# A change to a kernel

A Trainium2 kernel in Tile. Each change is traced through the code before it is run; then its result is given, and at the end why.

## The inputs

From the reference program:

~~~python
kernel_name = 'mk_gnn_preln_d1_gnn_r8_e6f850'
def setup_inputs(seed: int=0):
    np.random.seed(seed)
    _w = jnp.asarray
    def _rec_inputs():
        import jax
        import jax.numpy as jnp
        _gk = jax.random.key(seed)
        x = -0.000202 + 1 * jax.random.normal(jax.random.fold_in(_gk, 1), (12500, 128), jnp.float32)
        _s = jax.random.randint(jax.random.fold_in(_gk, 2), (200000,), 0, 12500, jnp.int32)
        _d = jax.random.randint(jax.random.fold_in(_gk, 3), (200000,), 0, 12500, jnp.int32)
        _loop = jnp.arange(12500, dtype=jnp.int32)
        src = jnp.concatenate([_s, _d, _loop])
        dst = jnp.concatenate([_d, _s, _loop])
        _o = jnp.argsort(dst, stable=True)
        src = src[_o]
        dst = dst[_o]
        edge_attr_20 = -8.62073e-06 + 0.999901 * jax.random.normal(jax.random.fold_in(_gk, 12), (412500, 20), jnp.float32)
        edge_weight = jax.random.uniform(jax.random.fold_in(_gk, 13), (412500,), jnp.float32, 0.0, 0.999999)
        return (x, src, dst, edge_attr_20, edge_weight)
    x, src, dst, edge_attr_20, edge_weight = _rec_inputs()
    def _L0_gnn_setup():
        import jax, jax.numpy as jnp
        import numpy as np
        N_ATOMS = 6250
        N_EDGES = 200000
        N_ATOM_BASIS = 128
        N_RBF = 20
        N_FILTERS = 128
        LOG2 = 0.6931471805599453
        def ssp(x):
            return jax.nn.softplus(x) - LOG2
        key = jax.random.key(seed)
        ks = jax.random.split(key, 16)
        x = jax.random.normal(ks[0], (N_ATOMS, N_ATOM_BASIS), dtype=jnp.float32)
        f_ij = jax.random.normal(ks[1], (N_EDGES, N_RBF), dtype=jnp.float32)
        rcut_ij = jax.random.uniform(ks[2], (N_EDGES,), dtype=jnp.float32)
        idx_i = jnp.sort(jax.random.randint(ks[3], (N_EDGES,), 0, N_ATOMS))
        idx_j = jax.random.randint(ks[4], (N_EDGES,), 0, N_ATOMS)
        s = lambda fi: 1.0 / np.sqrt(fi)
        W_in2f = jax.random.normal(ks[5], (N_ATOM_BASIS, N_FILTERS), dtype=jnp.float32) * s(N_ATOM_BASIS)
        W_f1 = jax.random.normal(ks[6], (N_RBF, N_FILTERS), dtype=jnp.float32) * s(N_RBF)
        b_f1 = jnp.zeros((N_FILTERS,), dtype=jnp.float32)
        W_f2 = jax.random.normal(ks[7], (N_FILTERS, N_FILTERS), dtype=jnp.float32) * s(N_FILTERS)
        b_f2 = jnp.zeros((N_FILTERS,), dtype=jnp.float32)
        W_o1 = jax.random.normal(ks[8], (N_FILTERS, N_ATOM_BASIS), dtype=jnp.float32) * s(N_FILTERS)
        b_o1 = jnp.zeros((N_ATOM_BASIS,), dtype=jnp.float32)
        W_o2 = jax.random.normal(ks[9], (N_ATOM_BASIS, N_ATOM_BASIS), dtype=jnp.float32) * s(N_ATOM_BASIS)
        b_o2 = jnp.zeros((N_ATOM_BASIS,), dtype=jnp.float32)
        return {'x': x, 'f_ij': f_ij, 'rcut_ij': rcut_ij, 'idx_i': idx_i, 'idx_j': idx_j, 'W_in2f': W_in2f, 'W_f1': W_f1, 'b_f1': b_f1, 'W_f2': W_f2, 'b_f2': b_f2, 'W_o1': W_o1, 'b_o1': b_o1, 'W_o2': W_o2, 'b_o2': b_o2}
    _L0_gnn_all = _L0_gnn_setup()
    _L0_gnn_in = {k: v for k, v in _L0_gnn_all.items() if k in ('W_in2f', 'W_f1', 'b_f1', 'W_f2', 'b_f2', 'W_o1', 'b_o1', 'W_o2', 'b_o2')}
    del _L0_gnn_all
    return {'x': x, 'src': src, 'dst': dst, 'edge_attr_20': edge_attr_20, 'edge_weight': edge_weight, 'L0_gnn_W_in2f': _L0_gnn_in['W_in2f'], 'L0_gnn_W_f1': _L0_gnn_in['W_f1'], 'L0_gnn_b_f1': _L0_gnn_in['b_f1'], 'L0_gnn_W_f2': _L0_gnn_in['W_f2'], 'L0_gnn_b_f2': _L0_gnn_in['b_f2'], 'L0_gnn_W_o1': _L0_gnn_in['W_o1'], 'L0_gnn_b_o1': _L0_gnn_in['b_o1'], 'L0_gnn_W_o2': _L0_gnn_in['W_o2'], 'L0_gnn_b_o2': _L0_gnn_in['b_o2']}
~~~

## The kernel

This version passes the check below. Parts that the changes do not touch are left out, as marked.

~~~python
from contextlib import ExitStack
import concourse.bass as bass
import concourse.tile as tile
from concourse import mybir
from concourse.ap import dram_disjoint_views
from concourse.masks import make_identity
from concourse._compat import with_exitstack
# ... lines 8 to 13 stand in the diff
PSUM = bass.MemoryType.PSUM
P = 128
TG = 16
# ... lines 17 to 23 stand in the diff
BG = 8
ZR = 8
ZN = 1
WR = 32
UT = 6
# ... lines 29 to 36 stand in the diff
def gnn_kernel(
    ctx: ExitStack,
# ... lines 39 to 56 left out
):
    nc = tc.nc
    N, D = x.shape
    NG, _, RBF, _ = f_t.shape
    NT = NG * TG
    assert D == P and src_t.shape == (P, NT)
    NTILE = ceil_div(N, P)
# ... lines 64 to 66 left out
    NBLK = NTILE
# ... lines 68 to 71 left out
    class Segment:
        def __init__(self, k):
# ... lines 74 to 77 left out
            self.b0 = max(0, own[0] - P // 2) // (P * BG) * BG
            self.b1 = min(NBLK, ceil_div(own[1] + P // 2, P * BG) * BG)
            mean = (SEGS[k] * TG * P - (own[1] - own[0])) / QT * P / N
            self.T = int(ceil_div(2 * (2 * mean + 4 * (2 * mean) ** 0.5), P))
            def low(m):
                return max(0, int(m - 5 * m ** 0.5)) // ZR * ZR
            self.low = low(mean)
            self.low_last = low(mean * (N % P or P) / P)
# ... lines 86 to 93 stand in the diff
            return (b * self.T + min(max(b - self.b0, 0), self.b1 - self.b0)) * P
    def sbuf(name, shape, dtype=F32):
        return const.tile(shape, dtype, name=name)
    def spread(t, n):
        return t[:, None, :].to_broadcast([t.shape[0], n, P])
    QN = QT * P
    NQ = ceil_div(N, QN)
    NC = NG * NCHUNK
    NPART = ceil_div(NC, P)
    WP = 3 * WR
# ... lines 104 to 111 left out
    ident = sbuf("ident", [P, P])
    eps = sbuf("eps", [P, 1])
    half = sbuf("half", [P, 1])
    win, wf1, wf2, wo1, wo2 = (sbuf(n, [P, P]) for n in ("win", "wf1", "wf2", "wo1", "wo2"))
# ... lines 116 to 118 left out
    before = sbuf("before", [P, P])
    spare = sbuf("spare", [P, 1])
    prow = sbuf("prow", [WP, 1])
    ones = sbuf("ones", [P, 1])
    flag = sbuf("flag", [1, 1], I32)
    after = sbuf("after", [P, P], F16)
    rest_of = sbuf("rest_of", [P, P], F16)
    turn = sbuf("turn", [P, NCHUNK, QT])
# ... lines 127 to 132 stand in the diff
    h3_t = [tc.dram_tile([r, 3 * P], BF16, name=f"h3_{i}") for i, (_, r) in enumerate(tables)]
    rel_d = tc.dram_tile([NC, CH], BF16, name="rel_d")
    sums = tc.dram_tile([SUMT * P, P], F32, name="sums")
    segs = [Segment(k) for k in range(len(SEGS))]
    ln = ctx.enter_context(tc.tile_pool(name="ln", bufs=2))
    state = ctx.enter_context(tc.tile_pool(name="state", bufs=1))
    early_room = state.tile([P, NTILE * P], F32, name="early_room", tag="agg")
    parts_c = [(c0, min(P, NC - c0)) for c0 in range(0, NC, P)]
# ... lines 141 to 150 left out
    def load_x(q):
        n = min(QT, NTILE - q * QT)
        full = min(n, N // P - q * QT)
        xb = ln.tile([P, QT, P], F32, name="xb")
# ... lines 155 to 164 left out
    def bounds(i, engine):
        h = heads[i]
        c0 = h.start
        while c0 < h.stop:
            t = table_of[c0]
            c1 = next((c for c in range(c0, h.stop) if table_of[c] != t), h.stop)
            engine.memset(base[:, c0:c1], float(tables[t][0]))
            engine.memset(last_w[:, c0:c1], float(tables[t][1] - WR))
            c0 = c1
            yield
    def shift(i):
# ... lines 176 to 181 left out
        nc.vector.tensor_reduce(bad[:, NFLAG - 1 - i:NFLAG - i], strays[:, h],
                                axis=mybir.AxisListType.X, op=ALU.max)
    def part_load(k):
        c0, n = parts_c[k]
# ... lines 186 to 191 left out
    def rel_store(k):
        c0, n = parts_c[k]
        nc.sync.dma_start(rel_d[c0:c0 + n, :], rel[:n, k, :])
    def ranges(psum):
        ends = ln.tile([P, 2, NPART], F32, name="ends", bufs=1)
        for i, op in enumerate((ALU.max, ALU.min)):
            for k in range(NPART):
                nc.vector.tensor_reduce(ends[:, i, k:k + 1], rel[:, k, :],
                                        axis=mybir.AxisListType.X, op=op)
                yield
        nc.vector.tensor_scalar(ends[:, 0, :], ends[:, 0, :], float(WR), None, op0=ALU.is_ge)
        nc.vector.tensor_scalar(ends[:, 1, :], ends[:, 1, :], 0.0, None, op0=ALU.is_lt)
        while quads:
# ... lines 205 to 211 stand in the diff
        early[0] = load_x(0)
# ... lines 213 to 220 stand in the diff
        nc.scalar.dma_start(bf2, b_f2[None, :].to_broadcast([P, P]))
        make_identity(nc, ident)
        for _ in bounds(0, nc.gpsimd):
# ... lines 224 to 244 left out
            nc.vector.memset(turn[:, :, t:t + 1], -1.0 if t % 2 else 1.0)
        nc.vector.tensor_scalar(prow_i, prow_i, 7, None, op0=ALU.logical_shift_right)
# ... lines 247 to 252 stand in the diff
        nc.tensor.matmul(b12, bf1.to_broadcast([P, P]), wf2, start=True, stop=True)
        nc.vector.tensor_add(bf12, b12, bf2)
    def late_loads():
        nc.sync.dma_start(wo1, w_o1)
        nc.sync.dma_start(wo2, w_o2)
        nc.sync.dma_start(bo1, b_o1[:, None])
# ... lines 259 to 269 stand in the diff
        if xb is None:
            xb = load_x(q)
            for _ in range(3):
                yield
        st = ln.tile([P, QT, 6], F32, name="st")
        mv = ln.tile([P, QT, 2], F32, name="mv")
        for i in range(n):
            nc.vector.bn_stats(st[:, i, :], xb[:, i, :])
# ... lines 278 to 282 left out
        ve = ln.tile([P, QT], F32, name="ve")
        nc.vector.tensor_scalar(ve[:, :n], mv[:, :n, 1], EPS, -0.5, op0=ALU.add, op1=ALU.mult)
        r2 = ln.tile([P, QT], F32, name="r2")
        nc.vector.tensor_mul(r2[:, :n], rs[:, :n], rs[:, :n])
        nc.vector.tensor_mul(r2[:, :n], r2[:, :n], ve[:, :n])
        nc.vector.scalar_tensor_tensor(rs[:, :n], r2[:, :n], 1.5, rs[:, :n],
                                       op0=ALU.add, op1=ALU.mult)
        for i in range(n):
# ... lines 291 to 310 stand in the diff
        for (b, rows), table in zip(tables, h3_t):
            lo = max(0, b - q * QN) // P
            hi = min(n, (b + rows - q * QN) // P)
            if lo < hi:
                r = q * QN + lo * P - b
                nc.sync.dma_start(
                    table[r:r + (hi - lo) * P, :].rearrange("(c p) f -> p c f", p=P),
                    hb[:, lo:hi, :, :].rearrange("p c k f -> p c (k f)"))
# ... lines 319 to 330 left out
        nc.scalar.activation(r, z, AF.Relu, bias=bias)
# ... lines 332 to 347 left out
    def x_load(xo, pieces):
        for p, cs, rows in pieces:
            nc.sync.dma_start(xo[:p, cs, :], x[rows, :].rearrange("(c p) f -> p c f", p=p))
    def x_bias(xo, pieces):
        for p, cs, rows in pieces:
            xi = xo[:p, cs, :]
            nc.vector.tensor_add(xi, xi, spread(bo2[:p, :], xi.shape[1]))
# ... lines 355 to 361 stand in the diff
        nc.tensor.matmul(z, wo1, sT, start=True, stop=True)
        a_n = quad.tile([P, 2, CH], F32, name="a_out", tag="a", bufs=2)[:, 0, :n * P]
        r_n = quad.tile([P, 2, CH], F32, name="r_out", tag="r", bufs=3)[:, 0, :n * P]
        nc.scalar.activation(a_n, z, AF.Abs, bias=bo1)
        softplus_logs(a_n)
        yield
        nc.vector.scalar_tensor_tensor(r_n, z, nbo1, a_n, op0=ALU.max, op1=ALU.add)
        yield
# ... lines 370 to 373 left out
        for p, cs, rows in pieces:
            xi = xo[:p, cs, :]
            nc.vector.tensor_add(xi, xi, v[:p, cs, :])
        yield
        for p, cs, rows in pieces:
            nc.sync.dma_start(out[rows, :].rearrange("(c p) f -> p c f", p=p), xo[:p, cs, :])
    def anyway(edge, quad, psum):
        none = edge.tile([P, SUMT // parts * P], F32, name="none", bufs=1)
        nc.vector.memset(none, 0.0)
        rows = sums[:, :].rearrange("(p a c) f -> a p (c f)", p=P, a=parts)
# ... lines 384 to 392 stand in the diff
                e = edge.tile([P, TG], I32, name=name)
                nc.sync.dma_start(e, t[:, bass.ds(g * TG, TG)])
                ends.append(e)
            rcut = edge.tile([P, TG], F32, name="rcut")
            nc.sync.dma_start(rcut, rcut_t[:, bass.ds(g * TG, TG)])
            src = edge.tile([P, TG], F32, name="src_f")
            nc.vector.tensor_copy(src, ends[0])
            a = edge.tile([P, NCHUNK, CH], F32, name="a")
# ... lines 401 to 408 stand in the diff
            other = edge.tile([P, TG], F32, name="other")
            row = edge.tile([P, TG], I32, name="row")
            for t in range(TG):
                c, i = divmod(t, QT)
                nodes = psum.tile([P, P], F32, name="nodes")
                nc.tensor.transpose(nodes, src[:, t:t + 1].to_broadcast([P, P]), ident)
                same = quad.tile([P, P], F32, name="same")
# ... lines 416 to 427 left out
                near = quad.tile([P, 3, P], BF16, name="near")
# ... lines 429 to 433 left out
                hg = quad.tile([P, P], F32, name="hg")
# ... lines 435 to 439 left out
                acc = psum.tile([P, P], F32, name="acc")
# ... lines 441 to 446 left out
        for t0 in range(0, NTILE, QT):
# ... lines 448 to 450 left out
            tps = psum.tile([P, QT, P], F32, name="t_out", tag="nodes")
            for i in range(n):
                nc.tensor.transpose(tps[:, i, :], o[:, i, :], ident)
            sT = quad.tile([P, QT, P], F32, name="sT")
            nc.scalar.activation(sT[:, :n, :], tps[:, :n, :], AF.Copy)
            z = psum.tile([P, 2, CH], F32, name="z_out", tag="z")[:, 0, :]
            for _ in finish(t0, n, sT[:, :n, :].rearrange("p c f -> p (c f)"), quad, psum, z):
                pass
# ... lines 459 to 470 stand in the diff
                half = seg.tiles(b) * P // 2
                v = seg.views[VIEWS][seg.row(b):seg.row(e), :].rearrange(
                    "(r c) f -> r (c f)", c=half)
                for q in range(0, 2 * (e - b), P):
                    n = min(P, 2 * (e - b) - q)
                    for r in range(low, half - low, ZN * ZR):
# ... lines 477 to 483 stand in the diff
                    put(b, e, seg.low)
            for b in range(full, NBLK):
                low = seg.low if b < NBLK - 1 else seg.low_last
                half = seg.tiles(b) * P // 2
                n = (half - 2 * low) // ZR
# ... lines 489 to 508 stand in the diff
                    cols = slice(g * TG, g * TG + w)
                    src_i = edge.tile([P, SB * TG], I32, name="src_i")
                    nc.sync.dma_start(src_i[:, :w], src_t[:, cols])
                    rcut = edge.tile([P, SB * TG], F32, name="rcut")
                    nc.sync.dma_start(rcut[:, :w], rcut_t[:, cols])
                    kept["cols"] = [w, src_i, rcut]
                self.cols = kept["cols"]
                self.at = slice(i % SB * TG, (i % SB + 1) * TG)
# ... lines 517 to 524 left out
            def rows(self, c):
# ... lines 526 to 528 left out
                at = k - heads[i].start
                self.near[c] = edge.tile([WP, P], BF16, name="near", bufs=8)
# ... lines 531 to 534 left out
            def columns(self):
                if len(self.cols) == 3:
                    w, src_i, _ = self.cols
                    part = edge.tile([P, SB * TG], I32, name="part")
# ... lines 539 to 562 left out
                    for t, half in ((1, -1.0), (2, 0.0)):
                        nc.vector.tensor_scalar(start_t[:, :, t], start_t[:, :, t], 0.5,
                                                seg.T * P / 2 + half, op0=ALU.mult, op1=ALU.add)
                    nc.vector.tensor_scalar(start_t[:, :, 3], row_t[:, 1, :, 3],
                                            seg.T * P - 1.0, None, op0=ALU.add)
                    self.cols += [blk, place, start]
# ... lines 569 to 579 stand in the diff
                nc.scalar.activation(a, z, AF.Abs, bias=bf1)
                nc.scalar.activation(a, a, AF.Exp, scale=-1.0)
                self.pair[c] = z, a
                nc.scalar.activation(a, a, AF.Ln, bias=half, scale=0.5)
            def hidden_end(self, c):
                z, a = self.pair[c]
                r = quad.tile([P, 2, CH], F32, name="r")
# ... lines 587 to 595 left out
            def rank(self, c):
                seg = self.seg
                if c == 0:
                    self.top = edge.tile([P, TG], F32, name="top")
                    self.slot = edge.tile([P, TG], I32, name="slot", bufs=4)
# ... lines 601 to 610 stand in the diff
            def rank_end(self, c):
                nc.vector.tensor_reduce(self.top[:, c * QT:(c + 1) * QT], free_v,
                                        axis=mybir.AxisListType.X, op=ALU.max)
                seg = self.seg
                if self.g * NCHUNK + c == seg.c1 - 1:
                    self.pass_on()
                    i = 6 * segs.index(seg)
                    used = self.used()
# ... lines 619 to 639 left out
            def used(self):
                used = state.tile([1, QT, NBLK], F32, name="used")
                nc.vector.tensor_copy(used.rearrange("p t b -> p (t b)"), free[0:1, :])
                return used
            def limit(self, k, op, bound, used):
                ext = state.tile([1, 1], F32, name="ext")
                nc.vector.tensor_reduce(ext, used, axis=mybir.AxisListType.XY,
                                        op=ALU.max if op == ALU.is_gt else ALU.min)
                nc.vector.tensor_scalar(bad[:, k:k + 1], ext, float(bound), None, op0=op)
            def window(self, c):
                at = quad.tile([WP, CH], BF16, name="at")
# ... lines 651 to 653 left out
            def bias(self, c):
# ... lines 655 to 659 left out
                else:
                    nc.scalar.activation(v, spread(bf12, QT), AF.Copy)
                return v
            def value(self, c, v):
                r = self.pair[c // 2 * 2][:, c % 2, :]
                for i in range(QT):
                    nc.tensor.matmul(v[:, i, :], r[:, i * P:(i + 1) * P], wf2,
                                     start=False, stop=True, skip_group_check=True)
# ... lines 668 to 676 stand in the diff
            def picked(self, c, ps):
                hg = quad.tile([P, QT, P], F32, name="hg", bufs=2)
                for i in range(QT):
                    j = c * QT + i
                    nc.scalar.activation(hg[:, i, :], ps[:, i, :], AF.Copy,
                                         scale=self.rcut[:, j:j + 1])
                return hg
            def message(self, c, v, hg):
                if c % 2 == 0:
                    kept["o"] = quad.tile([P, 2 * QT, RW], F32, name="o", bufs=4)
# ... lines 687 to 689 left out
                nc.vector.tensor_mul(o[:, :, :P], v, hg)
                views = self.seg.views
                for i in range(QT):
                    j = c * QT + i
                    put = nc.gpsimd.indirect_dma_start(
                        out=views[j % VIEWS],
                        out_offset=bass.IndirectOffsetOnAxis(ap=self.slot[:, j:j + 1], axis=0),
# ... lines 697 to 704 stand in the diff
                                                     mybir.DependencyReason.DATA),
                                reason="cleared slots")
        class Collect:
# ... lines 708 to 721 left out
            def load(self, u):
                if u >= len(self.units):
                    return
                b, nb, t0, nt = self.units[u]
# ... lines 726 to 733 left out
            def compare(self, u):
                _, nb, _, nt = self.units[u]
                n = nb * nt
                to = edge.tile([P, UT, P], F32, name="to", bufs=3)
# ... lines 738 to 741 left out
            def add(self, u):
                b0, nb, t0, nt = self.units[u]
                m, to = self.m.pop(u), self.to.pop(u)
                for j in range(nb * nt):
                    b, t = b0 + j // nt, t0 + j % nt
                    i = b % QT
                    if i == 0 and t == 0:
                        tag, bufs = self.banks[b // QT % len(self.banks)]
                        self.acc[b // QT] = psum.tile([P, QT, P], F32, name="acc", tag=tag,
                                                      bufs=bufs)
# ... lines 752 to 756 left out
            def ends(self, u):
                b0, nb, t0, nt = self.units[u]
                b = b0 + nb - 1
                return t0 + nt == self.seg.tiles(b) and (b % QT == QT - 1 or b == NBLK - 1)
            def keep(self):
                for b in self.done:
                    b0 = b // QT * QT
                    acc = self.acc.pop(b // QT)
                    if "agg" not in kept:
                        kept["agg"] = state.tile([P, NBLK, P], F32, name="agg")
                    sums_b = kept["agg"][:, b0:b + 1, :]
                    if self.seg is segs[0]:
                        nc.scalar.activation(sums_b, acc[:, :b + 1 - b0, :], AF.Copy)
                    else:
                        nc.vector.tensor_add(sums_b, sums_b, acc[:, :b + 1 - b0, :])
# ... lines 772 to 778 stand in the diff
        summed = []
        owed = []
        made = {}
        def part(name, upto, make):
            for j in range(made.get(name, -1) + 1, min(upto, NCH - 1) + 1):
                make(*of(j))
                made[name] = j
        def pairs(make):
            return lambda g, c: None if c % 2 else make(g, c)
        def rows(g, c):
            g.rows(c)
        def blocks(g, c):
            if c == 0:
                g.columns()
# ... lines 793 to 798 stand in the diff
            g.hidden_end(c)
        def window(g, c):
            g.window(c)
            ats[g.g * NCHUNK + c] = g.at_w
# ... lines 803 to 805 left out
        def ranks(j):
            if 0 <= j < NCH:
                g, c = of(j)
                g.rank(c)
                yield
                g.rank_end(c)
        tops, ps = [], {}
        def step(k, units=()):
# ... lines 814 to 819 stand in the diff
            if has(k):
                g, c = of(k)
                g.message(c, vs.pop(k), hgs.pop(k))
            for r in tops:
                for _ in r:
# ... lines 825 to 833 left out
            if has(k + 2):
                g, c = of(k + 2)
                ps[k + 2] = psum.tile([P, QT, P], F32, name="picked", tag="v", bufs=3)
# ... lines 837 to 845 left out
            ready = [ranks(j) for j in range(made["rank"] + 1, upto + 1)]
            made["rank"] = upto
            for r in ready[:-1]:
                for _ in r:
                    pass
            for r in ready[-1:]:
                next(r, None)
# ... lines 853 to 858 stand in the diff
                summed[:] = c, u
        zeros = {}
        units = {}
# ... lines 862 to 872 stand in the diff
            t0, i = due[j], j + 1
        at = [seg.c1 + 9 for seg in segs[:-1]]
        work = [sum(seg.tiles(b) for b in range(NBLK)) for seg in segs[:-1]]
        end = NCH + 6
        rate = {}
        while len(rate) < len(at):
            n = len(at) - len(rate)
# ... lines 880 to 884 left out
        todo = []
# ... lines 886 to 902 left out
        def x_ahead(homes):
            pending = []
            for q, xo in homes:
# ... lines 906 to 910 left out
                yield
                yield
                if len(pending) > 2:
                    x_bias(*pending.pop(0))
            for w in pending:
                yield
                x_bias(*w)
# ... lines 918 to 930 stand in the diff
                    yield q, as_quad(t.rearrange("p c k f -> p (c k f)")[:, :2 * CH].bitcast(F32))
        def late_homes():
# ... lines 933 to 945 stand in the diff
            part_load(1)
            late_loads()
            yield from bounds(1, nc.vector)
# ... lines 949 to 971 left out
        with tc.manual_schedule():
# ... lines 973 to 988 left out
            part("log", 0, hidden_log)
            next(ready, None)
            made["rank"] = 0
            next(h[0])
            part("rows", 1, rows)
            biases(psum)
            part("end", 0, hidden_end)
            bs[0] = groups[0].bias(0)
            group(1)
            aside = side()
# ... lines 999 to 1011 stand in the diff
                if k > NEXT - 3:
# ... lines 1013 to 1017 left out
            summed[0].add(summed[1])
# ... lines 1019 to 1063 left out
    with tc.If(missed > 0):
        with tc.tile_pool(name="any_e", bufs=2) as edge, tc.tile_pool(
            name="any_q", bufs=2
        ) as quad, tc.tile_pool(name="any_ps", bufs=1, space=PSUM) as psum:
            anyway(edge, quad, psum)
_WEIGHTS = ["W_in2f", "W_f1", "b_f1", "W_f2", "b_f2", "W_o1", "b_o1", "W_o2", "b_o2"]
def kernel(**inputs):
# ... lines 1071 to 1078 left out
    def padded(a, spread=0):
        more = np.arange(pad, dtype=a.dtype) * spread % x.shape[0]
# ... lines 1081 to 1084 left out
    f_t = np.pad(edge_attr, ((0, pad), (0, 0)))
    f_t = f_t.reshape(-1, NCHUNK, CH, n_rbf).transpose(0, 1, 3, 2)
# ... lines 1087 to 1097 left out
    args = [
        nc.dram_tensor(f"in_{k}", a.shape, mybir.dt.from_np(a.dtype), kind="ExternalInput").ap()
        for k, a in arrays.items()
    ]
    args.append(nc.dram_tensor("out_0", x.shape, F32, kind="ExternalOutput").ap())
# ... lines 1103 to 1106 left out
~~~

## The check

Each version is built for the chip and then run in the instruction-level simulator with its race detector on. The run must end, and the outputs must be finite and agree with the reference within bounds. A version can fail by a data race, a semaphore race, a deadlock, NaN or inf, wrong values, a read of memory that it has not written, or a refusal by the build. The simulator fills memory that was never written with NaN and refuses most reads of bytes that still belong to an earlier tile. Tile gives a tile its slot at its first write; tiles of one tag take their slots in the order in which the code first writes them, while other ready work may be reordered; a deadlock over slots is found when the kernel is built. The race detector takes semaphore waits and drains, with what follows from them, as order. Queue order serves between TensorE's matmuls and transposes, except in the row-tile case below; on another engine it does not order a compute instruction's write after an earlier compute instruction's read, whatever the distance. It also counts as data races, when nothing orders them, two engines on one PSUM bank and 32-partition quadrant, reads included; two matmuls from different row tiles of one tiling mode into one bank and quadrant; and two Pool instructions in which different Q7 cores both read or both write the same 16 partitions, the cores being counted from each operand's start partition. A wait on an engine's compute instruction covers its earlier compute instructions. Most reads of SBUF or PSUM bytes last written under another tensor's name are refused, padding included.

## Change 1, to the kernel above

~~~diff
--- before.py
+++ after.py
@@ -8,6 +8,7 @@
 F32 = mybir.dt.float32
 BF16 = mybir.dt.bfloat16
 F16 = mybir.dt.float16
+F32R = mybir.dt.float32r
 I32 = mybir.dt.int32
 AF = mybir.ActivationFunctionType
 ALU = mybir.AluOpType
@@ -17,7 +18,7 @@
 CH = 512
 NCHUNK = TG * P // CH
 QT = CH // P
-SEGS = (88, 40, 30, 14, 14, 8, 8)
+SEGS = (36,36,36,36,30,14,14)
 XK = 300
 RW = P + 1
 VIEWS = 16
@@ -29,8 +30,8 @@
 BIG = float(1 << 11)
 EPS = 1e-5
 FIRST = 64
-FILL = 16
 NEAR = 2 * P
+HALF = 64
 def ceil_div(a, b):
     return -(-a // b)
 @with_exitstack
@@ -86,8 +87,14 @@
             self.rows = self.row(NBLK)
             self.table = tc.dram_tile([self.rows, RW], F32, name=f"slots{k}")
             self.views = dram_disjoint_views(self.table[:, :], VIEWS + 1)
-            self.clears = []
-            self.cleared = self.c0 + (self.c1 - self.c0) // 2 if k == 0 else self.c0
+            def safe(more):
+                c = 0
+                while (c + 1) * each + 5 * ((c + 1) * each) ** 0.5 + more < self.low:
+                    c += 1
+                return c
+            each = CH / QT * P / N
+            self.clears = [], []
+            self.cleared = [self.c0, self.c0] if k else [safe(P / QT), safe(0)]
         def tiles(self, b):
             return self.T + (self.b0 <= b < self.b1)
         def row(self, b):
@@ -127,6 +134,9 @@
     places = sbuf("places", [P, P])
     bf12 = sbuf("bf12", [P, P])
     zero = sbuf("zero", [P, ZR * RW])
+    FP = HALF + 2 * RBF
+    whl = sbuf("whl", [FP, 2, P], F32R)
+    minus = sbuf("minus", [FP, 1])
     bad = sbuf("bad", [1, NFLAG])
     none = sbuf("none", [P, 3 * P], BF16)
     h3 = tc.dram_tile([NTILE * P, 3 * P], BF16, name="h3")
@@ -205,7 +215,7 @@
             yield
         worst = ln.tile([P, 1], F32, name="worst_rel", bufs=1)
         nc.vector.tensor_reduce(worst, ends, axis=mybir.AxisListType.XY, op=ALU.max)
-        nbad = psum.tile([P, QT, P], F32, name="nbad", tag="acc")[:1, 0, :1]
+        nbad = room_ps[0][:1, 2, :1]
         nc.tensor.matmul(nbad, worst, ones, start=True, stop=True)
         nc.vector.tensor_copy(bad[:, NFLAG - 3:NFLAG - 2], nbad)
     def constants():
@@ -213,8 +223,10 @@
         part_load(0)
         first_load(0)
         nc.sync.dma_start(win, w_in2f)
-        for j in range(NCHUNK):
-            nc.sync.dma_start(wf1[32 * j:32 * j + RBF, :], w_f1)
+        for i in range(2):
+            for h in range(2):
+                r = HALF * h + RBF * i
+                nc.sync.dma_start(wf1[r:r + RBF, :], w_f1)
         nc.scalar.preload_act_table_set("natural_log_exp_and_others")
         nc.scalar.dma_start(bf1, b_f1[:, None])
         nc.scalar.dma_start(wf2, w_f2)
@@ -247,6 +259,14 @@
         nc.vector.tensor_copy(prow, prow_i)
         nc.vector.scalar_tensor_tensor(after, ident, BIG, after, op0=ALU.mult, op1=ALU.add)
         nc.vector.tensor_scalar(rest_of, after, -1.0, 1.0, op0=ALU.mult, op1=ALU.add)
+    def weights():
+        for r in (0, HALF):
+            w = slice(r, r + 2 * RBF)
+            nc.scalar.activation(whl[w, 0, :], wf1[w, :], AF.Copy)
+            nc.vector.tensor_sub(whl[w, 1, :], wf1[w, :], whl[w, 0, :].bitcast(F32))
+        low = ident[:FP, :].rearrange("p (h r) -> p h r", r=HALF)[:, :, RBF:2 * RBF]
+        nc.vector.tensor_reduce(minus, low, axis=mybir.AxisListType.XY, op=ALU.add)
+        nc.vector.tensor_scalar(minus, minus, -1.0, None, op0=ALU.mult)
     def biases(psum):
         nc.vector.tensor_scalar(nbf1, bf1, -1.0, None, op0=ALU.mult)
         b12 = psum.tile([P, QT, P], F32, name="b12", tag="acc")[:, 0, :]
@@ -259,11 +279,12 @@
         nc.sync.dma_start(bo2, b_o2[None, :].to_broadcast([P, P]))
     def late_biases(psum):
         nc.vector.tensor_scalar(nbo1, bo1, -1.0, None, op0=ALU.mult)
-        b12 = psum.tile([P, QT, P], F32, name="b12_out", tag="acc")[:, 0, :]
+        b12 = room_ps[0][:, 2, :]
         nc.tensor.matmul(b12, bo1.to_broadcast([P, P]), wo2, start=True, stop=True)
         nc.vector.tensor_add(bo2, b12, bo2)
     early = {}
     quads = []
+    room_ps = []
     def make_h(q, psum):
         n = min(QT, NTILE - q * QT)
         xb = early.pop(q, None)
@@ -291,20 +312,31 @@
             nc.vector.tensor_scalar(xb[:, i, :], xb[:, i, :], mv[:, i, 0:1], rs[:, i:i + 1],
                                     op0=ALU.subtract, op1=ALU.mult)
         yield
-        xps = psum.tile([P, QT, P], F32, name="xps", tag="acc")
-        for i in range(n):
-            nc.tensor.transpose(xps[:, i, :], xb[:, i, :], ident)
         xT = ln.tile([P, QT, P], F32, name="xT")
-        nc.scalar.activation(xT[:, :n, :], xps[:, :n, :], AF.Relu)
-        yield
-        hps = psum.tile([P, QT, P], F32, name="hps", tag="acc")
-        for i in range(n):
-            nc.tensor.matmul(hps[:, i, :], xT[:, i, :], win, start=True, stop=True)
+        left = ln.tile([P, QT, P], F32, name="left")
         hb = ln.tile([P, QT, 3, P], BF16, name="hb")
-        nc.scalar.activation(hb[:, :n, 0, :], hps[:, :n, :], AF.Copy)
-        yield
-        left = ln.tile([P, QT, P], F32, name="left")
-        nc.vector.tensor_sub(left[:, :n, :], hps[:, :n, :], hb[:, :n, 0, :])
+        if q < 2:
+            halves = [slice(0, n)]
+        else:
+            halves = [slice(i, min(i + 2, n)) for i in range(0, n, 2)]
+        def ps(name, w):
+            if q < 2:
+                return psum.tile([P, QT, P], F32, name=name, tag="acc")
+            return room_ps[0][:, :w.stop - w.start, :]
+        for w in halves:
+            xps = ps("xps", w)
+            for i in range(w.start, w.stop):
+                nc.tensor.transpose(xps[:, i - w.start, :], xb[:, i, :], ident)
+            nc.scalar.activation(xT[:, w, :], xps[:, :w.stop - w.start, :], AF.Relu)
+            yield
+        for w in halves:
+            hps = ps("hps", w)
+            for i in range(w.start, w.stop):
+                nc.tensor.matmul(hps[:, i - w.start, :], xT[:, i, :], win, start=True, stop=True)
+            nc.scalar.activation(left[:, w, :], hps[:, :w.stop - w.start, :], AF.Copy)
+            nc.scalar.activation(hb[:, w, 0, :], left[:, w, :], AF.Copy)
+            yield
+        nc.vector.tensor_sub(left[:, :n, :], left[:, :n, :], hb[:, :n, 0, :])
         nc.scalar.activation(hb[:, :n, 1, :], left[:, :n, :], AF.Copy)
         yield
         nc.vector.tensor_sub(hb[:, :n, 2, :], left[:, :n, :], hb[:, :n, 1, :])
@@ -355,7 +387,7 @@
     def finish(t0, n, sT, quad, psum, z, xo=None, bank=("v", 3)):
         pieces = x_pieces(t0, n)
         if xo is None:
-            xo = quad.tile([P, QT, P], F32, name="xo", bufs=6)
+            xo = quad.tile([P, QT, P], F32, name="xo", bufs=4)
             x_load(xo, pieces)
             x_bias(xo, pieces)
         z = z[:, :n * P]
@@ -384,9 +416,10 @@
         for a in range(parts):
             nc.sync.dma_start(rows[a], none)
         with tc.For_i(0, NG, 1) as g:
-            f = edge.tile([P, CH], F32, name="f")
+            f = edge.tile([P, 2, CH], F32, name="f")
             for j in range(NCHUNK):
-                nc.sync.dma_start(f[32 * j:32 * j + RBF, :],
+                r = HALF * (j % 2)
+                nc.sync.dma_start(f[r:r + RBF, j // 2, :],
                                   f_t[bass.ds(g, 1), j].rearrange("b k n -> k (b n)"))
             ends = []
             for name, t in (("src", src_t), ("dst", dst_t)):
@@ -401,8 +434,8 @@
             r = edge.tile([P, NCHUNK, CH], F32, name="r")
             for c in range(NCHUNK):
                 z = psum.tile([P, 2, CH], F32, name="z")[:, 0, :]
-                nc.tensor.matmul(z, wf1[32 * c:32 * c + RBF, :], f[32 * c:32 * c + RBF, :],
-                                 start=True, stop=True)
+                w = slice(HALF * (c % 2), HALF * (c % 2) + RBF)
+                nc.tensor.matmul(z, wf1[w, :], f[w, c // 2, :], start=True, stop=True)
                 softplus_parts(a[:, c, :], r[:, c, :], z, bf1)
             softplus_end(a, r)
             count = edge.tile([P, TG], F32, name="count")
@@ -459,12 +492,14 @@
     with tc.tile_pool(name="edge", bufs=2) as edge, tc.tile_pool(
         name="quad", bufs=3
     ) as quad, tc.tile_pool(name="psum", bufs=1, space=PSUM) as psum, tc.tile_pool(name="state_ps", bufs=1, space=PSUM) as state_ps:
-        NB = 2
         SB = 8
         kept = {}
+        fts = [state.tile([P, 2, CH], F32, name=f"f{i}") for i in range(2)]
         free = state_ps.tile([P, CH], F32, name="free")[:, :QB]
         free_v = free.rearrange("p (t b) -> p t b", b=NBLK)
-        count_ps = state_ps.tile([P, P], F32, name="count_ps")
+        bank = state_ps.tile([P, QT, P], F32, name="count_ps")
+        count_ps = bank[:, 0, :]
+        room_ps.append(bank[:, 1:, :])
         def clear(seg):
             todo = []
             def put(b, e, low):
@@ -477,7 +512,8 @@
                         w = min(ZN * ZR, half - low - r)
                         todo.append((
                             v[q:q + n, r * RW:(r + w) * RW].rearrange("r (k f) -> r k f", f=ZR * RW),
-                            zero[:n, None, :].to_broadcast([n, w // ZR, ZR * RW])))
+                            zero[:n, None, :].to_broadcast([n, w // ZR, ZR * RW]),
+                            int(b != seg.b0)))
             full = (NBLK - 1) // BG * BG
             for b, e in ((0, seg.b0), (seg.b0, min(seg.b1, full)), (seg.b1, full)):
                 if b < e:
@@ -489,20 +525,15 @@
                 for r in range(2):
                     r0 = seg.row(b) + r * half + low
                     todo.append((seg.views[VIEWS][r0:r0 + n * ZR, :]
-                                 .rearrange("(q c) f -> q (c f)", c=ZR), zero[:n, :]))
+                                 .rearrange("(q c) f -> q (c f)", c=ZR), zero[:n, :], 1))
             return todo
         class Group:
             def __init__(self, g):
                 self.g = g
                 self.seg = next(s for s in segs if s.g0 * NCHUNK <= g * NCHUNK < s.c1)
                 self.n = min(NCHUNK, NCH - g * NCHUNK)
-                if g % NB == 0:
-                    f = edge.tile([P, NB, CH], F32, name="f")
-                    for j in range(NCHUNK):
-                        nc.sync.dma_start(f[32 * j:32 * j + RBF, :, :],
-                                          f_t[g:g + NB, j].rearrange("b k n -> k b n"))
-                    kept["f"] = f
-                self.f = kept["f"][:, g % NB, :]
+                if g < 2:
+                    self.load_f()
                 i = g - self.seg.g0
                 if i % SB == 0:
                     w = min(SB, ceil_div(self.seg.c1, NCHUNK) - g) * TG
@@ -569,11 +600,41 @@
                 self.rcut, self.blk, self.place, self.start = (t[:, self.at] for t in self.cols[2:])
             def hidden(self, c):
                 z = psum.tile([P, 2, CH], F32, name="z")
-                for k in range(2):
-                    rows = slice(32 * (c + k), 32 * (c + k) + RBF)
-                    nc.tensor.matmul(z[:, k, :], wf1[rows, :], self.f[rows, :],
-                                     start=True, stop=True)
+                if self.g < 2:
+                    for k in range(2):
+                        rows = slice(HALF * k, HALF * k + RBF)
+                        nc.tensor.matmul(z[:, k, :], wf1[rows, :], self.f[rows, c // 2, :],
+                                         start=True, stop=True)
+                else:
+                    fs = self.fs.pop(c)
+                    for i in range(2):
+                        for k in range(2):
+                            rows = slice(HALF * k, HALF * k + 2 * RBF)
+                            nc.tensor.matmul(z[:, k, :], whl[rows, i, :], fs[rows, :],
+                                             start=i == 0, stop=i == 1)
                 self.pair[c] = z
+            def load_f(self):
+                self.f = fts[self.g % 2]
+                if self.g in (2, 3):
+                    nc.vector.memset(self.f[32:HALF], 0.0)
+                f = f_t[self.g].rearrange("(q h) k n -> h k q n", h=2)
+                for i in range(1 + (self.g > 1)):
+                    for h in range(2):
+                        r = HALF * h + RBF * i
+                        nc.sync.dma_start(self.f[r:r + RBF, :, :], f[h])
+                self.fh, self.fs = {}, {}
+            def split(self, c):
+                if self.g > 1:
+                    fh = quad.tile([FP, CH], F32R, name="fh", bufs=1)
+                    nc.scalar.activation(fh, self.f[:FP, c // 2, :], AF.Copy)
+                    self.fh[c] = fh
+            def split_end(self, c):
+                if self.g > 1:
+                    fs = quad.tile([FP, CH], F32R, name="fs", bufs=2)
+                    nc.vector.scalar_tensor_tensor(fs, self.fh.pop(c).bitcast(F32), minus,
+                                                   self.f[:FP, c // 2, :],
+                                                   op0=ALU.mult, op1=ALU.add)
+                    self.fs[c] = fs
             def hidden_log(self, c):
                 z = self.pair[c]
                 a = quad.tile([P, 2, CH], F32, name="a", bufs=2)
@@ -601,10 +662,17 @@
                 k = self.g * NCHUNK + c
                 if k > seg.c0:
                     self.pass_on()
-                if k == seg.cleared and k > seg.c0:
+                for i, at in enumerate(seg.cleared):
+                    if k != at or k == seg.c0:
+                        continue
                     used = self.used()
-                    self.limit(6 * len(segs), ALU.is_gt, seg.low, used[:, :, :NBLK - 1])
-                    self.limit(6 * len(segs) + 1, ALU.is_gt, seg.low_last, used[:, :, NBLK - 1:])
+                    if i == 0:
+                        self.limit(6 * len(segs), ALU.is_gt, seg.low, used[:, :, :seg.b1])
+                    else:
+                        self.limit(6 * len(segs) + 1, ALU.is_gt, seg.low,
+                                   used[:, :, seg.b1:NBLK - 1])
+                        self.limit(6 * len(segs) + 2, ALU.is_gt, seg.low_last,
+                                   used[:, :, NBLK - 1:])
                 nc.tensor.matmul(free, after, self.inb[c], start=k == seg.c0, stop=False,
                                  skip_group_check=True)
                 kept["inb"] = self.inb[c]
@@ -668,9 +736,6 @@
                 return v
             def pick(self, c, at, ps):
                 near = self.near.pop(c)
-                if self.seg is segs[0]:
-                    for _ in range(FILL):
-                        nc.tensor.matmul(ps[:, 0, :], at[:, :P], near, start=True, stop=True)
                 for i in range(QT):
                     nc.tensor.matmul(ps[:, i, :], at[:, i * P:(i + 1) * P], near,
                                      start=i == 0, stop=i == QT - 1, skip_group_check=True)
@@ -697,8 +762,10 @@
                         in_=o[:, i, :],
                         in_offset=None,
                     )
-                    if i == 0 and self.g * NCHUNK + c == self.seg.cleared:
-                        for name in self.seg.clears:
+                    due = [self.seg.clears[w] for w, d in enumerate(self.seg.cleared)
+                           if i == 0 and self.g * NCHUNK + c == d]
+                    for names in due:
+                        for name in names:
                             tc.add_manual_dep(
                                 put.ins, name,
                                 mybir.DependencyInfo(mybir.DependencyClass.Sync,
@@ -772,7 +839,7 @@
                 self.done = []
         groups = {}
         NEXT = table_of.index(1) - 1
-        LG, LW, LR, LZ = 12, 6, 6, 4
+        LG, LF, LW, LR, LZ = 12, 8, 6, 6, 4
         def of(k):
             return groups[k // NCHUNK], k % NCHUNK
         hgs, ats, vs, bs = {}, {}, {}, {}
@@ -793,6 +860,13 @@
             g.blocks(c)
         def hidden(g, c):
             g.hidden(c)
+        def filters(g, c):
+            if c == 0 and g.g >= 2:
+                g.load_f()
+        def split(g, c):
+            g.split(c)
+        def split_end(g, c):
+            g.split_end(c)
         def hidden_log(g, c):
             g.hidden_log(c)
         def hidden_end(g, c):
@@ -814,6 +888,7 @@
             def has(j):
                 return 0 <= j < NCH
             group((k + LG) // NCHUNK)
+            part("filters", k + LF, filters)
             part("rows", min(k + LW, 2 * k + 3, NEXT if k < NEXT - 3 else NCH), rows)
             for c, u in units:
                 c.load(u + AHEAD)
@@ -853,6 +928,8 @@
                 tops.append(r)
             part("log", min(k + LZ - 1, made["hidden"]), pairs(hidden_log))
             part("hidden", k + LZ, pairs(hidden))
+            part("split_end", min(k + LZ + 1, made.get("split", -1)), pairs(split_end))
+            part("split", k + LZ + 2, pairs(split))
             for c, u in units:
                 if summed:
                     summed[0].add(summed[1])
@@ -862,11 +939,13 @@
         collects = [Collect(seg) for seg in segs]
         AHEAD = 3
         clears = [(seg, d) for seg in segs for d in clear(seg)]
-        due = [seg.cleared - 20 if seg is segs[0] else seg.c0 - 10 for seg in segs]
-        todo = [sum(seg is s for s, _ in clears) for seg in segs]
+        jobs = [(segs[0], 0), *((seg, 1) for seg in segs)]
+        due = [seg.cleared[i] - 12 + 2 * (seg is not segs[0]) for seg, i in jobs]
+        todo = [sum(seg is s and (d[2] == i or s is not segs[0]) for s, d in clears)
+                for seg, i in jobs]
         t0, i = 0, 0
-        while i < len(segs):
-            j = max(range(i, len(segs)), key=lambda j: sum(todo[i:j + 1]) / (due[j] - t0))
+        while i < len(jobs):
+            j = max(range(i, len(jobs)), key=lambda j: sum(todo[i:j + 1]) / (due[j] - t0))
             n = sum(todo[i:j + 1])
             for m in range(n):
                 zeros.setdefault(t0 + m * (due[j] - t0) // n, []).append(clears.pop(0))
@@ -918,13 +997,13 @@
         def as_quad(t):
             return t.rearrange("p (c f) -> p c f", f=P)
         xs = {}
-        NX = 14
+        NX = 12
         def early_homes():
             for q in range(NX):
-                if q < 6:
-                    yield q, quad.tile([P, QT, P], F32, name="xo", bufs=6)
-                elif q < 12:
-                    yield q, ln.tile([P, QT, P], F32, name="xo", tag=("xb", "xT", "left")[q // 2 - 3],
+                if q < 4:
+                    yield q, quad.tile([P, QT, P], F32, name="xo", bufs=4)
+                elif q < 10:
+                    yield q, ln.tile([P, QT, P], F32, name="xo", tag=("xb", "xT", "left")[q // 2 - 2],
                                      bufs=2)
                 else:
                     t = ln.tile([P, QT, 3, P], BF16, name="xo", tag="hb", bufs=2)
@@ -933,13 +1012,15 @@
             t = None
             for q in range(NX, NQ):
                 i = (q - NX) % 2
+                if NX + 8 <= q < NX + 10:
+                    yield q, quad.tile([P, QT, P], F32, name="xh", tag="hg", bufs=2)
+                    continue
                 if i == 0:
                     if q < NX + 8:
                         t = edge.tile([P, NCHUNK, CH], BF16, name="xr", tag="rel", bufs=4)
                         t = t.rearrange("p c e -> p (c e)").bitcast(F32)
                     else:
-                        t = edge.tile([P, NB, CH], F32, name="xf", tag="f")
-                        t = t.rearrange("p b e -> p (b e)")
+                        t = fts[(q - NX - 10) // 2].rearrange("p b e -> p (b e)")
                 yield q, as_quad(t[:, i * CH:(i + 1) * CH])
         def rest():
             first_load(1)
@@ -999,13 +1080,15 @@
             x_early, x_late = x_ahead(early_homes()), x_ahead(late_homes())
             for k in range(-3, max(NCH, max(units) + 1)):
                 for seg, d in zeros.get(k, ()):
-                    seg.clears.append(nc.sync.dma_start(*d).ins.name)
+                    seg.clears[d[2]].append(nc.sync.dma_start(*d[:2]).ins.name)
                 now = units.get(k, ())
                 for c, u in now:
                     if u == 0:
                         for i in range(AHEAD):
                             c.load(i)
                 step(k, now)
+                if k == 1:
+                    weights()
                 if k >= -1:
                     for m in h:
                         next(m, None)
~~~

### Trace

1. The diff, hunk by hunk.
- `F32R` is added, `SEGS` is rebalanced, `FILL` goes, and `HALF = 64` comes in.
- `Segment`: `clears` becomes two lists and `cleared` two chunk indices.
- New const tiles are `whl` [104, 2, 128] F32R and `minus` [104, 1], with `FP = 64 + 2·20 = 104`.
- `nbad` and `b12_out` move from tag `acc` to `room_ps[0]`.
- `wf1` is loaded at rows 0, 64, 20 and 84.
- New `weights()`.
- `make_h`: `xps` and `hps` use `room_ps[0]` in halves for q ≥ 2, and `left` is copied from `hps`.
- `xo` goes from 6 to 4 bufs.
- `anyway`: `f` becomes [P, 2, CH].
- `fts` is two persistent tiles; `count_ps` grows to a whole bank shared with `room_ps`.
- `clear` entries carry a class 0 or 1.
- `Group`: new `load_f`, `split`, `split_end` (tags `fh`, `fs`); `hidden` gets F32R matmuls.
- `rank` has three limits; the filler matmuls go; `message` has two sets of manual dependencies.
- `step` gains three parts, the clear schedule is split, the x homes are renumbered, and `weights()` runs at k == 1.

2. Sizes. There are 412500 edges and 2048 per group, so NG = 202. The old `SEGS` sum to 202, and the new give 144 + 30 + 28 = 202. NBLK = 98, NQ = 25, NCHUNK = 4, QT = 4.

3. Who writes `fts` before the first read?
- For g = 0 and 1, `range(1 + (self.g > 1))` gives i = 0 only, so rows 0–19 and 64–83 are written. `hidden` reads `slice(HALF * k, HALF * k + RBF)`, exactly those rows.
- For g = 2 and 3, `memset(self.f[32:HALF], 0.0)` writes rows 32–63. The DMAs write 0–19, 64–83, 20–39 and 84–103.
- The union is rows 0–103, all of `self.f[:FP]` that `split` and `split_end` read. Rows 40–63 keep their zeros for later groups.
- The memset starts at partition 32, a quadrant edge. Its overlap with the DMA on rows 32–39 is a tracked write after write on one tile, with the memset first.

4. Reload order of `fts`. `load_f` for group g is traced when k + 8 = 4g.
- For g = 2 that is k = 0. Group 0's last read, `hidden(2)`, is traced at k + 4 = 2, so k = −2, which is earlier.
- For g = 3 it is k = 4; `hidden(6)` is at k = 2.
- In general, group g−2's last read is `split_end` of chunk 4g−6, at k + 5 = 4g−6, so k = 4g−11, before 4g−8.
- `split(4g)` comes at k = 4g−6, after the load. Program order gives each reader the right group.

5. Slots of `fh` (1) and `fs` (2). For j = 8: `split` at k = 2, `split_end` at k = 3, `hidden` at k = 4. `split(10)` at k = 4 finds `fh` already read. At most one `fs` is pending at a time, so no slot cycle forms. `weights()` at k == 1 precedes `split_end(8)`, the first reader of `minus`, and `hidden(8)`, the first reader of `whl`.

6. Arithmetic of the split.
- `low` sums identity columns 20–39 and 84–103, so `minus` is −1 on rows 20–39 and 84–103 and zero elsewhere.
- `fs` therefore holds f on rows 0–19 and f − fh on rows 20–39.
- `whl[w, 0]` and `whl[w, 1]` hold the high and low weight on both copies.
- `wf1` rows 0–39 and 64–103 are all loaded, matching `slice(r, r + 2 * RBF)`.
- The result depends on what an F32R write keeps. If it keeps all fp32 bits, fh = f, and the low rows and low weight are zero. If it rounds, rows 0–19 become fh, rows 20–39 the remainder, and the four products sum to W·f.
- The second reading agrees with the reference. The Trainium skill does not say which holds, nor whether ScalarE and VectorE may write F32R.

7. PSUM in `hidden`. `z` is [P, 2, 512] fp32, two banks. Row tile 0 writes only bank `z[:, 0, :]` and row tile 64 only `z[:, 1, :]`. The Trainium skill, PSUM — Partial Sum Buffer, says that a first matmul clears written-bits only in its own bank. So `start=i == 0` on k = 1 leaves k = 0's group intact, and i = 1 accumulates. Both operands start at partition 0 or 64. With one buffer, each bank of `z` keeps the same row tile on every trip.

8. The shared bank. `bank` is [P, 4, 128] fp32, 2048 bytes, one bank.
- `count_ps` is slot 0, `room_ps[0][:, :2]` slots 1–2, and `room_ps[0][:, 2]` slot 3.
- All users are views of one tile, so Tile serialises different engines on it.
- Each `xps` half is read by its Relu before the `yield`. Each `hps` half is read once, into `left`, before the `yield`. Two interleaved `make_h` calls therefore cannot overwrite a live value.
- The last quad has n = 98 − 96 = 2, one half.
- `nbad` is [1, 1] at partition 0 with a 128-row contraction, and `b12` is consumed by the next line.
- Can `start=True` in these matmuls clear bits in the bank that `count_ps` shares? The instruction that writes `count_ps` is left out. The printed yields fall only between whole operations.

9. Flags. `rank` now writes `bad` at 42, 43 and 44, one more than before. `NFLAG` is not printed and the diff does not change it. The printed writers use `NFLAG − 1 − i` and `NFLAG − 3`, so a clash at 44 cannot be decided here. A flag that rises leads into `anyway`. There f rows `HALF * (j % 2)`, column `j // 2` match the matmul's `w` and `c // 2`, and `wf1` rows 0–19 and 64–83 are loaded.

10. Clears.
- `each` = 128·128/12500 = 1.31. Segment 0 has 73728 edges, and with about 2230 self-loops removed, mean ≈ 183 and low = 112. That figure rests on `own`, which is left out.
- `safe(0)`: c+1 = 53 gives 69.5 + 41.7 = 111.2; 54 gives 112.9. It returns 53.
- `safe(32)`: c+1 = 35 gives 45.9 + 33.9 + 32 = 111.7. It returns 35.
- Dues are 23, 41, then c0 − 10 = 134 and so on, all above `t0`.
- For segment 0, `b0` should be 0, so class-0 entries lead the list and match job (0, 0).
- Every clear is issued before its due step, so its name is listed when `message` reaches chunk 35 or 53.
- Outside the last block, earlier scatters stay outside cleared rows if no block passes 112 in either direction. The 5σ margin makes that likely, and the limits test it.
- For later segments both lists attach at c0.

11. Homes for x.
- q 0–3 use `xo`, q 4–9 index 0, 1, 2 of the tag tuple, and q 10–11 use `hb`.
- q 12–19 use four `rel` tiles and q 20–21 use `hg`.
- q 22–23 use `fts[0]` and q 24 uses `fts[1]`.
- `fts[1]` is last read for group 201 near k = 801. The `hg` tag has two slots, and `picked` needs them until the last chunk. Taking both early would deadlock.
- The line that starts `x_late` is left out. The old home in tag `f` came at q ≥ 22, two quads later than these `hg` homes.

12. Removed filler matmuls. They read `at` and `near` and wrote `ps`. The remaining first matmul does the same with `start=i == 0`, so its waits cover the same producers.

13. Space. The `fts` tiles take 8 KiB against the old `f` tag's 8 KiB. `fh`, `fs` and `whl` add 7 KiB, and `xo` frees 4 KiB. The net is about 3 KiB, and the total cannot be formed. PSUM keeps its bank count, since `count_ps` was padded to a bank already.

14. Weighing. No fault follows from the printed lines. The open risks, in order of being met, are a build refusal over F32R writes or space, and a slot deadlock on `hg`. The riskiest new access is `split` reading `self.f[:FP, c // 2, :]`, closed by `memset(self.f[32:HALF], 0.0)` together with the four DMAs. The forecast is a pass, with moderate confidence.

Verdict before the run: it passes the check (chance of passing: 62 in 100).

### Result

The version passed the check. It also gave the right result on a Trainium2 chip.

## Why change 1 passed

A near version read memory that it had not written, or went out of bounds:

~~~text
RuntimeError: Attempt to read data for sbuf tensor f_413 (id: 82) accessed memory that's potentially conflicting with
  - f_229 (line 609, id: 45)
~~~

From that version to this one (the hunks that bear on the fault; 17 others are left out):

~~~diff
--- before.py
+++ after.py
@@ -489,4 +495,5 @@
         SB = 8
         kept = {}
+        fts = [state.tile([P, 2, CH], F32, name=f"f{i}") for i in range(2)]
         free = state_ps.tile([P, CH], F32, name="free")[:, :QB]
         free_v = free.rearrange("p (t b) -> p t b", b=NBLK)
@@ -607,23 +615,25 @@
                 self.pair[c] = z
             def load_f(self):
-                self.f = edge.tile([P, 2, CH], F32, name="f")
-                if self.g < 2:
+                self.f = fts[self.g % 2]
+                if self.g in (2, 3):
                     nc.vector.memset(self.f[32:HALF], 0.0)
                 f = f_t[self.g].rearrange("(q h) k n -> h k q n", h=2)
-                for i in range(2):
+                for i in range(1 + (self.g > 1)):
                     for h in range(2):
                         r = HALF * h + RBF * i
                         nc.sync.dma_start(self.f[r:r + RBF, :, :], f[h])
-                self.fs = {}
+                self.fh, self.fs = {}, {}
             def split(self, c):
-                if self.g == 0 and c == 0:
-                    return
-                f = self.f[:FP, c // 2, :]
-                fh = quad.tile([FP, CH], F32R, name="fh", bufs=1)
-                nc.scalar.activation(fh, f, AF.Copy)
-                fs = quad.tile([FP, CH], F32R, name="fs", bufs=FSB)
-                nc.vector.scalar_tensor_tensor(fs, fh.bitcast(F32), minus, f,
-                                               op0=ALU.mult, op1=ALU.add)
-                self.fs[c] = fs
+                if self.g > 1:
+                    fh = quad.tile([FP, CH], F32R, name="fh", bufs=1)
+                    nc.scalar.activation(fh, self.f[:FP, c // 2, :], AF.Copy)
+                    self.fh[c] = fh
+            def split_end(self, c):
+                if self.g > 1:
+                    fs = quad.tile([FP, CH], F32R, name="fs", bufs=2)
+                    nc.vector.scalar_tensor_tensor(fs, self.fh.pop(c).bitcast(F32), minus,
+                                                   self.f[:FP, c // 2, :],
+                                                   op0=ALU.mult, op1=ALU.add)
+                    self.fs[c] = fs
             def hidden_log(self, c):
                 z = self.pair[c]
~~~

The easiest place to break was the read `self.f[:FP, c // 2, :]` in `split` and `split_end`. It covers rows 0–103, but the four DMAs fill only rows 0–39 and 64–103. Rows 40–63 need another writer under the same tensor name.

Two lines supply it. `self.f = fts[self.g % 2]` keeps two tensors alive for the whole loop. `nc.vector.memset(self.f[32:HALF], 0.0)` writes the gap once in each, at groups 2 and 3, before the first `split` that reads that tensor, which `if self.g > 1` holds back until then.

The near version took a fresh `edge.tile([P, 2, CH], F32, name="f")` per group and ran the memset only for `self.g < 2`. From group 2 on, rows 40–63 still belonged to the slot's earlier tile. The message names two `f` tensors, `f_413` reading over `f_229`; they are likely groups 2 and 0, and it does not name the rows.

The deciding rule stands in the check, and the message reports its breach: most reads of bytes last written under another tensor's name are refused, padding included. The stale rows were likely zeros, and the matmuls read only `slice(HALF * k, HALF * k + 2 * RBF)`, so harm on a chip looks unlikely (not run). This version also ran correctly on the chip.

The trace in hindsight. Step 3 decided it: persistent `fts`, the memset and four DMAs cover rows 0–103 under one name.

Step 5 holds in the order of the code: `hidden(8)` at k = 4 takes its `fs` before `split_end(10)` makes the next at k = 5. The second buffer lets that write start while the matmuls of `hidden(8)` still run.

Step 10's low = 112 rested on the left-out `own`. Steps 8, 9, 11 and 13 rested on unseen lines or totals: the instruction that writes `count_ps`, `NFLAG`, the start of `x_late`, and space.

The result settles F32R writes building, space, the `hg` slots and the shared bank. It does not show whether index 44 clashes with another flag, or whether `anyway` ran.

To carry over. When a change widens a read across partitions that no DMA fills, check that those rows are written under the very tensor being read. A one-time memset serves a persistent tile, but not a pool tile that is allocated anew on each trip.
